# Decoder layer: self-attention, cross-attention with contextual positions, and routed experts

A Trainium2 kernel in raw Bass, and a series of changes to it. Each change is traced through the code, then its result is given.

The layer is built from separate builders, each with its own `ExitStack` of SBUF and PSUM buffers and semaphores and one block in which every engine has its own program. `build_self_attention` walks 256 pairs of 128-query tiles with slot `s` alternating by pair and `x` selecting the tile. The sync engine loads queries, keys and values, the tensor engine forms scores, transposes the probabilities and multiplies by the values, the scalar engine takes the exponential, and the vector engine finds row maxima and normalises. Inside the block, order between engines comes from counting semaphores, most of them with thresholds that are functions of the pair index. `open_block` gives semaphores their starting counts behind a barrier and clears them on exit.

## The kernel

This version passes the check below. Parts that the changes do not touch are left out, as marked.

~~~python
from contextlib import ExitStack
import concourse.bass as bass
from concourse import mybir
F32 = mybir.dt.float32
U32 = mybir.dt.uint32
ALU = mybir.AluOpType
ACT = mybir.ActivationFunctionType
AX = mybir.AxisListType
B, SEQ, D = 4, 1024, 512
ROWS = B * SEQ
ROW_TILES = ROWS // 128
KT = D // 128
HEADS, DH = 16, 32
A_HEADS = B * HEADS
A_SCALE = 8.0
E, H = 8, 64
N_LOADS = 15
EPS = 1e-5
D_HEAD = DH
NPOS = 64
QT = 128
LEVELS = [32, 16, 8, 4, 2]
NL = len(LEVELS)
PAD = 96
SCALE = 1.0 / float(DH) ** 0.5
def allocators(nc, ctx):
    sems = []
    def sb(name, shape, dt=F32):
        return ctx.enter_context(nc.sbuf_tensor(name, shape, dt))
    def ps(name, shape, dt=F32):
        return ctx.enter_context(nc.psum_tensor(name, shape, dt))
    def sem(name, at_first=0):
        sems.append((ctx.enter_context(nc.semaphore(name)), at_first))
        return sems[-1][0]
    return sb, ps, sem, sems
def open_block(nc, ctx, sems):
    def clear():
        for s, _ in sems:
            nc.gpsimd.sem_clear(s)
        nc.all_engine_barrier()
    for s, at_first in sems:
        if at_first:
            nc.gpsimd.sem_inc(s, at_first)
    nc.all_engine_barrier()
    ctx.callback(clear)
    return ctx.enter_context(nc.Block())
def slots(sem, name, at_first=1):
    return [sem(f"{name}{x}", at_first) for x in range(2)]
def dma_slots(sem, name):
    return slots(sem, name, 16)
def norm_buffers(sb, sem, name):
# ... lines 52 to 55 left out
    return t
def norm_measure(nc, dve, t, x, j, rows):
    nc.vector.bn_stats(t["stats"][x][:, :], rows).then_inc(t["s_stats"][x], 1)
    dve.wait_ge(t["s_stats"][x], j + 2)
    dve.sem_inc(t["s_held"], 1)
# ... lines 61 to 63 left out
def norm_root(nc, act, t, x, j):
    act.wait_ge(t["s_var"][x], j + 2)
    nc.scalar.activation(t["std"][x][:, :], t["mv"][x][:, 1:2], ACT.Sqrt).then_inc(t["s_std"][x], 1)
def norm_scale(nc, dve, t, x, j, out, rows):
    dve.wait_ge(t["s_std"][x], j + 2)
    nc.vector.reciprocal(t["rstd"][x][:, :], t["std"][x][:, :]).then_inc(t["s_rstd"][x], 1)
    dve.wait_ge(t["s_rstd"][x], j + 2)
    return nc.vector.tensor_scalar(out, rows, t["mv"][x][:, 0:1], t["rstd"][x][:, 0:1], ALU.subtract, ALU.mult)
def build_memory_projections(nc, ctx_t, wk_t, bk, wv_t, bv, k_heads, v_heads):
    with ExitStack() as ctx:
# ... lines 74 to 85 left out
        GROUPS = 16
        @block.sync
        def _(sp):
            for dst, src in ((wk, wk_t), (wv, wv_t)):
                sp.dma_start(dst[:, :, :], src.rearrange("(k p) n -> p k n", p=128)).then_inc(s_w, 16)
            for dst, src in ((bk_row, bk), (bv_row, bv)):
                sp.dma_start(dst[:, :], src.rearrange("(a n) -> a n", a=1)).then_inc(s_w, 16)
            with sp.Fori(0, B) as b:
                sp.wait_ge(s_used, b + 1)
                sp.dma_start(tokens[:, :, :], ctx_t[bass.ds(b, 1)].rearrange("a (k p) t -> (a p) k t", p=128))\
                    .then_inc(s_tokens, 16)
                for g in range(GROUPS):
                    n = g % 4
                    sp.wait_ge(s_sb[n], 4 * b + g // 4 + 2)
                    if g < 8:
                        f, half = g // 2, g % 2
                        dst = k_heads[bass.ds(b, 1), f * 128:(f + 1) * 128, half * 512:(half + 1) * 512]
                        sp.dma_start(dst.rearrange("a p t -> (a p) t"), out_sb[n][:, :]).then_inc(s_out[n], 16)
                    else:
                        dst = v_heads[bass.ds(b * HEADS, HEADS), :, g - 8, :]
                        sp.dma_start(dst.rearrange("h p d -> p h d"),
                                     out_sb[n][:, :].rearrange("p (h d) -> p h d", h=HEADS)).then_inc(s_out[n], 16)
            for n in range(4):
                sp.wait_ge(s_out[n], 16 * (4 * B + 1))
        @block.tensor
        def _(pe):
            pe.wait_ge(s_w, 64)
            pe.wait_ge(s_ones, 1)
            with pe.Fori(0, B) as b:
                pe.wait_ge(s_tokens, 16 * (b + 1))
                for g in range(GROUPS):
# ... lines 117 to 132 left out
                    mm.then_inc(s_acc[n], 1)
                pe.wait_ge(s_acc[(GROUPS - 1) % 4], 4 * (b + 1))
                pe.sem_inc(s_used, 1)
        def drain(eng, copy, mine):
# ... lines 137 to 143 left out
        def _(dve):
            nc.vector.memset(ones[:, :], 1.0).then_inc(s_ones, 1)
            drain(dve, nc.vector.tensor_copy, range(0, GROUPS, 2))
        @block.scalar
        def _(act):
            drain(act, nc.scalar.copy, range(1, GROUPS, 2))
        @block.gpsimd
        def _(pool):
            pass
def row_tile(a, j, x):
    return a[bass.ds((2 * j + x) * 128, 128), :]
def build_self_projections(nc, x_rows, wq, bq, wk, bk, wv, bv, xn_rows, q_heads, k_heads, v_heads, ident_dram):
    with ExitStack() as ctx:
        sb, ps, sem, sems = allocators(nc, ctx)
# ... lines 158 to 199 left out
        def _(dve):
            nc.vector.memset(ones[:, :], 1.0).then_inc(s_ones, 1)
            with dve.Fori(0, ROW_TILES // 2) as j:
                for x in range(2):
                    dve.wait_ge(s_x[x], 16 * (j + 2))
                    norm_measure(nc, dve, norm, x, j, xt[x][:, :])
                for x in range(2):
                    dve.wait_ge(s_xnout[x], 16 * (j + 1))
                    dve.wait_ge(s_turn[x], j + 1)
                    norm_scale(nc, dve, norm, x, j, xn[x][:, :], xt[x][:, :]).then_inc(s_xn[x], 1)
                for x in range(2):
                    dve.wait_ge(s_mm[x], j + 2)
                    dve.wait_ge(s_outk[x], 16 * (j + 1))
                    for c4 in range(4):
                        ins = nc.vector.tensor_copy(
                            qk_sb["k"][x][:, :, :, :].rearrange("d h (o c) r -> d o c h r", c=4)[:, :, c4],
                            out_ps["k"][x][c4 * DH:(c4 + 1) * DH, :].rearrange("p (o h r) -> p o h r", h=2, r=64))
                    ins.then_inc(s_evk[x], 1)
                    dve.wait_ge(s_outv[x], 16 * (j + 1))
                    nc.vector.tensor_copy(v_sb[x][:, :, :], out_ps["v"][x][:, :].rearrange("p (h n) -> p h n", h=2))\
                        .then_inc(s_evv[x], 1)
        @block.scalar
        def _(act):
            with act.Fori(0, ROW_TILES // 2) as j:
                for x in range(2):
                    norm_root(nc, act, norm, x, j)
                for x in range(2):
                    act.wait_ge(s_turn[x], j + 2)
                    act.wait_ge(s_mm[x], j + 1)
                    nc.scalar.copy(xT[x][:, :], turn_ps[x][:, :, :].rearrange("p k r -> p (k r)")).then_inc(s_xT[x], 1)
                for x in range(2):
                    act.wait_ge(s_mm[x], j + 2)
                    act.wait_ge(s_outq[x], 16 * (j + 1))
                    for c4 in range(4):
                        ins = nc.scalar.copy(
                            qk_sb["q"][x][:, :, :, :].rearrange("d h (o c) r -> d o c h r", c=4)[:, :, c4],
                            out_ps["q"][x][c4 * DH:(c4 + 1) * DH, :].rearrange("p (o h r) -> p o h r", h=2, r=64))
                    ins.then_inc(s_evq[x], 1)
        @block.tensor
        def _(pe):
            pe.wait_ge(s_w, 16 * 7)
            pe.wait_ge(s_ones, 1)
            with pe.Fori(0, ROW_TILES // 2) as j:
                for x in range(2):
                    pe.wait_ge(s_xn[x], j + 2)
                    pe.wait_ge(s_xT[x], j + 1)
                    for k in range(KT):
                        mm = nc.tensor.transpose(turn_ps[x][:, k, :], xn[x][:, k * 128:(k + 1) * 128], ident[:, :])
                    mm.then_inc(s_turn[x], 1)
                for x in range(2):
                    pe.wait_ge(s_xT[x], j + 2)
                    pe.wait_ge(s_evq[x], j + 1)
                    pe.wait_ge(s_evk[x], j + 1)
                    for n in "qk":
                        for o in range(4):
                            dst = out_ps[n][x][:, o * 128:(o + 1) * 128]
                            for k in range(KT):
                                nc.tensor.matmul(dst, w[n][:, k, o * 128:(o + 1) * 128], xT[x][:, k * 128:(k + 1) * 128],
                                                 start=(k == 0), stop=False)
                            nc.tensor.matmul(dst, brow[n][:, o * 128:(o + 1) * 128], ones[:, :], start=False, stop=True)
                    pe.wait_ge(s_evv[x], j + 1)
                    for h in range(2):
                        for odd in range(2):
                            dst = out_ps["v"][x][odd * 64:(odd + 1) * 64, h * 256:(h + 1) * 256]
                            for k in range(KT):
                                nc.tensor.matmul(dst, xT[x][:, k * 128 + h * 64:k * 128 + (h + 1) * 64],
                                                 w["v"][:, k, odd * 256:(odd + 1) * 256], start=(k == 0), stop=False)
                            mm = nc.tensor.matmul(dst, ones[:, 0:64], brow["v"][:, odd * 256:(odd + 1) * 256],
                                                  start=False, stop=True)
                    mm.then_inc(s_mm[x], 1)
        @block.gpsimd
        def _(pool):
            pass
def build_self_attention(nc, q_heads, k_heads, v_heads, reach, ident_dram):
    with ExitStack() as ctx:
        sb, ps, sem, sems = allocators(nc, ctx)
        ident = sb("a_ident", [128, 128])
        qs = [sb(f"a_q{s}", [DH, 2, QT]) for s in range(2)]
        ks = [sb(f"a_k{s}", [DH, SEQ]) for s in range(2)]
        vs = [sb(f"a_v{s}", [128, 8, DH]) for s in range(2)]
        probs = [sb(f"a_probs{x}", [128, SEQ]) for x in range(2)]
        pt = [sb(f"a_pt{x}", [128, 8, QT]) for x in range(2)]
        rowmax, bias, den, rden = ([sb(f"a_{n}{x}", [128, 1]) for x in range(2)] for n in ("max", "bias", "den", "rden"))
        o_sb = [sb(f"a_o{x}", [128, DH]) for x in range(2)]
        score_ps = [ps(f"a_score{x}", [128, 2, 512]) for x in range(2)]
        pt_ps = ps("a_ptps", [128, 8, QT])
        o_ps = [ps(f"a_ops{x}", [128, 512]) for x in range(2)]
        s_const = sem("a_const")
        s_qk, s_v = slots(sem, "a_qk", 0), slots(sem, "a_vload", 0)
        (s_scored, s_max, s_bias, s_exp, s_turned, s_kept_a, s_kept_d, s_pv, s_rden, s_norm) = (
            sem(f"a_s{n}") for n in ("scored", "max", "bias", "exp", "turned", "kept_a", "kept_d", "pv", "rden", "norm"))
        s_out = dma_slots(sem, "a_out")
        block = open_block(nc, ctx, sems)
        n_pairs = A_HEADS * 4
        last = n_pairs - 1
        def pairs(eng, step):
            step(0, 0)
            with eng.Fori(0, (n_pairs - 2) // 2) as j:
                step(2 * j + 1, 1)
                step(2 * j + 2, 0)
            step(last, 1)
        def early(i, n=1):
            return isinstance(i, int) and i < n
        @block.sync
        def _(sp):
            sp.dma_start(ident[:, :], ident_dram).then_inc(s_const, 16)
            def load(i, s):
                if not early(i, 2):
                    sp.wait_ge(s_scored, 2 * i - 2)
                head = i // 4
                sp.dma_start(qs[s][:, :, :], q_heads[bass.ds(head, 1), :, bass.ds((i % 4) * 2 * QT, 2 * QT)]
                             .rearrange("a d (x q) -> (a d) x q", x=2)).then_inc(s_qk[s], 16)
                sp.dma_start(ks[s][:, :], k_heads[bass.ds(head, 1)].rearrange("a d t -> (a d) t")).then_inc(s_qk[s], 16)
                if not early(i, 2):
                    sp.wait_ge(s_pv, 2 * i - 2)
                sp.dma_start(vs[s][:, :, :], v_heads[bass.ds(head, 1)].rearrange("a p c d -> (a p) c d")).then_inc(s_v[s], 16)
            pairs(sp, load)
        @block.tensor
        def _(pe):
            pe.wait_ge(s_const, 16)
            def scores(i, s, x):
                g = 2 * i + x
                if x == 0:
                    pe.wait_ge(s_qk[s], 32 * (i // 2 + 1))
                if not early(i):
                    pe.wait_ge(s_exp, g - 1)
                for n in range(2):
                    mm = nc.tensor.matmul(score_ps[x][:, n, :], qs[s][:, x, :], ks[s][:, n * 512:(n + 1) * 512],
                                          start=True, stop=True)
                mm.then_inc(s_scored, 1)
            def turn(i, x):
                g = 2 * i + x
                pe.wait_ge(s_exp, g + 1)
                if not early(g):
                    pe.wait_ge(s_kept_a, g)
                    pe.wait_ge(s_kept_d, g)
                for c in range(8):
                    mm = nc.tensor.transpose(pt_ps[:, c, :], probs[x][:, c * 128:(c + 1) * 128], ident[:, :])
                mm.then_inc(s_turned, 1)
            def values(i, s, x):
                g = 2 * i + x
                pe.wait_ge(s_kept_a, g + 1)
                pe.wait_ge(s_kept_d, g + 1)
                if x == 0:
                    pe.wait_ge(s_v[s], 16 * (i // 2 + 1))
                if x or not early(i):
                    pe.wait_ge(s_norm, g if x else g - 1)
                for c in range(8):
                    mm = nc.tensor.matmul(o_ps[x][:, 0:DH], pt[x][:, c, :], vs[s][:, c, :], start=(c == 0), stop=(c == 7))
                mm.then_inc(s_pv, 1)
            def step(i, s):
                first, final = early(i), isinstance(i, int) and i == last
                scores(i, s, 1)
                if not first:
                    values(i - 1, 1 - s, 1)
                turn(i, 0)
                if not final:
                    scores(i + 1, 1 - s, 0)
                values(i, s, 0)
                turn(i, 1)
            scores(0, 0, 0)
            pairs(pe, step)
            values(last, 1, 1)
        @block.vector
        def _(dve):
            def peak(i, x):
                g = 2 * i + x
                dve.wait_ge(s_scored, g + 1)
                nc.vector.tensor_reduce(rowmax[x][:, :], score_ps[x][:, :, :], AX.XY, ALU.max).then_inc(s_max, 1)
                if not early(i):
                    dve.wait_ge(s_exp, g - 1)
                dve.wait_ge(s_max, g + 1)
                nc.vector.tensor_scalar(bias[x][:, :], rowmax[x][:, :], -A_SCALE, None, ALU.mult).then_inc(s_bias, 1)
            def keep(i, x):
                g = 2 * i + x
                dve.wait_ge(s_turned, g + 1)
                if not early(i):
                    dve.wait_ge(s_pv, g - 1)
                nc.vector.tensor_copy(pt[x][:, 0:4, :], pt_ps[:, 0:4, :]).then_inc(s_kept_d, 1)
            def norm(i, x):
                g = 2 * i + x
                dve.wait_ge(s_exp, g + 1)
                if x or not early(i):
                    dve.wait_ge(s_norm, g if x else g - 1)
                nc.vector.reciprocal(rden[x][:, :], den[x][:, :]).then_inc(s_rden, 1)
                dve.wait_ge(s_pv, g + 1)
                dve.wait_ge(s_rden, g + 1)
                dve.wait_ge(s_out[x], 32 * i + 16)
                nc.vector.tensor_scalar(o_sb[x][:, :], o_ps[x][:, 0:DH], rden[x][:, 0:1], None, ALU.mult).then_inc(s_norm, 1)
            def step(i, s):
                first, final = early(i), isinstance(i, int) and i == last
                peak(i, 1)
                keep(i, 0)
                if not first:
                    norm(i - 1, 1)
                if not final:
                    peak(i + 1, 0)
                keep(i, 1)
                norm(i, 0)
            peak(0, 0)
            pairs(dve, step)
            norm(last, 1)
        @block.scalar
        def _(act):
            def expo(i, x):
                g = 2 * i + x
                act.wait_ge(s_bias, g + 1)
                if not early(i):
                    act.wait_ge(s_turned, g - 1)
                    act.wait_ge(s_rden, g - 1)
                nc.scalar.activation(probs[x][:, :], score_ps[x][:, :, :].rearrange("p a b -> p (a b)"), ACT.Exp,
                                     bias=bias[x][:, :], scale=A_SCALE, accum_out=den[x][:, :]).then_inc(s_exp, 1)
            def keep(i, x):
                g = 2 * i + x
                act.wait_ge(s_turned, g + 1)
                if not early(i):
                    act.wait_ge(s_pv, g - 1)
                nc.scalar.copy(pt[x][:, 4:8, :], pt_ps[:, 4:8, :]).then_inc(s_kept_a, 1)
            def send(i, x):
                g = 2 * i + x
                act.wait_ge(s_norm, g + 1)
                for half in range(2):
                    act.dma_start(reach(i, x, half), o_sb[x][half * 64:(half + 1) * 64, :]).then_inc(s_out[x], 16)
            def step(i, s):
                first, final = early(i), isinstance(i, int) and i == last
                expo(i, 1)
                keep(i, 0)
                if not first:
                    send(i - 1, 1)
                if not final:
                    expo(i + 1, 0)
                keep(i, 1)
                send(i, 0)
            expo(0, 0)
            pairs(act, step)
            send(last, 1)
            for x in range(2):
                act.wait_ge(s_out[x], 32 * n_pairs + 16)
        @block.gpsimd
        def _(pool):
            pass
def build_self_output(nc, ctx_rows, xn_rows, x_rows, wf, bf, wq_t, bq, x1_rows, q_heads, ident_dram):
    with ExitStack() as ctx:
        sb, ps, sem, sems = allocators(nc, ctx)
        w_f, w_q = sb("o_wf", [128, KT, D]), sb("o_wq", [128, KT, D])
        bf_row, bq_row = sb("o_bf", [1, D]), sb("o_bq", [1, D])
        ones, ident = sb("o_ones", [1, 128]), sb("o_ident", [128, 128])
        att, xn, xr, cn, cT, x1, x1n, x1T, q_sb = ([sb(f"o_{n}{x}", [128, D]) for x in range(2)] for n in (
            "att", "xn", "xr", "cn", "cT", "x1", "x1n", "x1T", "qsb"))
        turn_ps, f_ps, turn2_ps, q_ps = ([ps(f"o_{n}{x}", [128, KT, 128]) for x in range(2)] for n in ("tps", "fps", "t2ps", "qps"))
        s_w, s_ones = sem("o_w"), sem("o_ones")
        s_sum, s_cn, s_turn, s_cT, s_f, s_x1, s_x1n, s_turn2, s_x1T, s_q, s_qsb = (
            slots(sem, f"o_s{n}") for n in ("sum", "cn", "turn", "cT", "f", "x1", "x1n", "turn2", "x1T", "q", "qsb"))
        s_att, s_xr, s_x1out, s_qout = (dma_slots(sem, f"o_s{n}") for n in ("att", "xr", "x1out", "qout"))
        n1, n2 = norm_buffers(sb, sem, "o_n1"), norm_buffers(sb, sem, "o_n2")
        block = open_block(nc, ctx, sems)
        @block.sync
        def _(sp):
            sp.dma_start(ident[:, :], ident_dram).then_inc(s_w, 16)
            for dst, a in ((w_f, wf), (w_q, wq_t)):
                sp.dma_start(dst[:, :, :], a.rearrange("(k p) n -> p k n", p=128)).then_inc(s_w, 16)
            for dst, a in ((bf_row, bf), (bq_row, bq)):
                sp.dma_start(dst[:, :], a.rearrange("(a n) -> a n", a=1)).then_inc(s_w, 16)
            with sp.Fori(0, ROW_TILES // 2) as j:
                for x in range(2):
# ... lines 465 to 472 left out
                for x in range(2):
                    sp.wait_ge(s_qsb[x], j + 2)
                    t = 2 * j + x
                    dst = q_heads[bass.ds(t // 8, 1), :, bass.ds((t % 8) * 128, 128)]
                    sp.dma_start(dst.rearrange("a (o p) t -> (a p) o t", p=128),
                                 q_sb[x][:, :].rearrange("p (o t) -> p o t", o=4)).then_inc(s_qout[x], 16)
# ... lines 479 to 482 left out
        def _(dve):
            nc.vector.memset(ones[:, :], 1.0).then_inc(s_ones, 1)
            with dve.Fori(0, ROW_TILES // 2) as j:
                for x in range(2):
                    dve.wait_ge(s_att[x], 32 * (j + 1) + 16)
                    nc.vector.tensor_tensor(att[x][:, :], att[x][:, :], xn[x][:, :], ALU.add).then_inc(s_sum[x], 1)
                    dve.wait_ge(s_sum[x], j + 2)
                    norm_measure(nc, dve, n1, x, j, att[x][:, :])
                for x in range(2):
                    dve.wait_ge(s_turn[x], j + 1)
                    norm_scale(nc, dve, n1, x, j, cn[x][:, :], att[x][:, :]).then_inc(s_cn[x], 1)
                for x in range(2):
                    dve.wait_ge(s_f[x], j + 2)
                    dve.wait_ge(s_xr[x], 16 * (j + 2))
                    dve.wait_ge(s_x1out[x], 16 * (j + 1))
                    nc.vector.tensor_tensor(x1[x][:, :], f_ps[x][:, :, :].rearrange("p k n -> p (k n)"), xr[x][:, :], ALU.add)\
                        .then_inc(s_x1[x], 1)
                    dve.wait_ge(s_x1[x], j + 2)
                    norm_measure(nc, dve, n2, x, j, x1[x][:, :])
                for x in range(2):
                    dve.wait_ge(s_turn2[x], j + 1)
                    norm_scale(nc, dve, n2, x, j, x1n[x][:, :], x1[x][:, :]).then_inc(s_x1n[x], 1)
        @block.scalar
        def _(act):
            with act.Fori(0, ROW_TILES // 2) as j:
                for x in range(2):
                    norm_root(nc, act, n1, x, j)
                for x in range(2):
                    act.wait_ge(s_turn[x], j + 2)
                    act.wait_ge(s_f[x], j + 1)
                    nc.scalar.copy(cT[x][:, :], turn_ps[x][:, :, :].rearrange("p k r -> p (k r)")).then_inc(s_cT[x], 1)
                for x in range(2):
                    norm_root(nc, act, n2, x, j)
                for x in range(2):
                    act.wait_ge(s_turn2[x], j + 2)
                    act.wait_ge(s_q[x], j + 1)
                    nc.scalar.copy(x1T[x][:, :], turn2_ps[x][:, :, :].rearrange("p k r -> p (k r)")).then_inc(s_x1T[x], 1)
                for x in range(2):
                    act.wait_ge(s_q[x], j + 2)
                    act.wait_ge(s_qout[x], 16 * (j + 1))
                    nc.scalar.copy(q_sb[x][:, :], q_ps[x][:, :, :].rearrange("p o t -> p (o t)")).then_inc(s_qsb[x], 1)
        @block.tensor
        def _(pe):
            pe.wait_ge(s_w, 16 * 5)
            pe.wait_ge(s_ones, 1)
            with pe.Fori(0, ROW_TILES // 2) as j:
# ... lines 529 to 534 left out
                for x in range(2):
# ... lines 536 to 538 left out
                    for k in range(KT):
                        nc.tensor.matmul(dst, cT[x][:, k * 128:(k + 1) * 128], w_f[:, k, :], start=(k == 0), stop=False)
                    nc.tensor.matmul(dst, ones[:, :], bf_row[:, :], start=False, stop=True).then_inc(s_f[x], 1)
                for x in range(2):
                    pe.wait_ge(s_x1n[x], j + 2)
# ... lines 544 to 557 left out
        @block.gpsimd
        def _(pool):
            pass
def build_cope_attention(nc, n_pairs, q_heads, k_heads, v_heads, pos_emb, reach, ident_dram):
    with ExitStack() as ctx:
# ... lines 563 to 623 left out
        last = n_pairs - 1
        def pairs(eng, step):
            step(0, 0)
            step(1, 1)
            with eng.Fori(1, n_pairs // 2 - 1) as j:
                step(2 * j, 0)
                step(2 * j + 1, 1)
            step(last - 1, 0)
            step(last, 1)
        def early(i, n=1):
            return isinstance(i, int) and i < n
# ... lines 635 to 641 left out
        def _(sp):
            sp.dma_start(ident[:, :], ident_dram).then_inc(s_const, 16)
            sp.dma_start(emb[:, :], pos_emb).then_inc(s_const, 16)
            def load_queries(i, s):
                if not early(i, 2):
                    sp.wait_ge(s_scored, 2 * i - 2)
                head = i // 4
                sp.dma_start(qs[s][:, :, :], q_heads[bass.ds(head, 1), :, bass.ds((i % 4) * 2 * QT, 2 * QT)]
                             .rearrange("a d (x q) -> (a d) x q", x=2)).then_inc(s_qk[s], 16)
                sp.dma_start(ks[s][:, :], k_heads[bass.ds(head, 1)].rearrange("a d t -> (a d) t")).then_inc(s_qk[s], 16)
            def load_values(i, s):
                if not early(i, 2):
                    sp.wait_ge(s_pv, 2 * i - 1)
                sp.dma_start(vs[s][:, :, :], v_heads[bass.ds(i // 4, 1)].rearrange("a p c d -> (a p) c d")).then_inc(s_v[s], 16)
            def step(i, s):
                if not (isinstance(i, int) and i == last):
                    load_queries(i + 1, 1 - s)
                load_values(i, s)
            load_queries(0, 0)
            pairs(sp, step)
        @block.tensor
        def _(pe):
            pe.wait_ge(s_const, 32)
            def scores(i, s, x):
                g = 2 * i + x
                if x == 0:
                    pe.wait_ge(s_qk[s], 32 * (i // 2 + 1))
                if not early(g):
                    pe.wait_ge(s_taken, g)
                for n in range(2):
                    mm = nc.tensor.matmul(score_ps[:, n, :], qs[s][:, x, :], ks[s][:, n * 512:(n + 1) * 512],
                                          start=True, stop=True)
                mm = nc.tensor.matmul(table_ps[:, 0:NPOS], qs[s][:, x, :], emb[:, :], start=True, stop=True)
                mm.then_inc(s_scored, 1)
            def turn(i, s, x):
                g = 2 * i + x
                pe.wait_ge(s_exp[x], i + 2)
                pe.wait_ge(s_ptcopy, g + 1)
                for c in range(8):
                    mm = nc.tensor.transpose(pt_ps[:, c, :], probs[x][:, c * 128:(c + 1) * 128], ident[:, :])
                mm.then_inc(s_turned, 1)
            def values(i, s, x):
# ... lines 684 to 693 left out
                mm.then_inc(s_pv, 1)
            def step(i, s):
                final = isinstance(i, int) and i == last
                for x in range(2):
# ... lines 698 to 710 left out
        def _(act):
            def take_gate(i, x):
                g = 2 * i + x
                act.wait_ge(s_scored, g + 1)
                if not early(i):
                    act.wait_ge(s_scan, g - 1)
# ... lines 717 to 726 left out
            def spread(i, l, x):
# ... lines 728 to 736 left out
                if l == 0:
                    if early(i) and x == 0:
                        act.wait_ge(s_pad, 5)
                    src = table[x][:, 0:2 * b].unsqueeze(1).to_broadcast([128, SEQ // b, 2 * b])
                    nc.scalar.activation(out, src, ACT.Copy).then_inc(s_copy, 1)
                else:
                    src = window(l - 1, x)[:, :, 0:2 * b].unsqueeze(2).to_broadcast([128, SEQ // b // 2, 2, 2 * b])
                    nc.scalar.activation(out.rearrange("p (j s) e -> p j s e", s=2), src, ACT.Copy).then_inc(s_copy, 1)
            def past(i, x):
                act.wait_ge(s_w, 2 * i + x + 1)
# ... lines 747 to 754 left out
            def keep(i, x):
                g = 2 * i + x
                act.wait_ge(s_turned, g + 1)
                act.wait_ge(s_pv, g + 1)
                nc.scalar.activation(pt[:, :, :], pt_ps[:, :, :], ACT.Copy).then_inc(s_ptcopy, 1)
            def norm(i, x):
                g = 2 * i + x
                act.wait_ge(s_pv, 2 * i + 3)
                act.wait_ge(s_rden[x], i + 2)
                act.wait_ge(s_out[x], 16 * (i + 1))
                nc.scalar.activation(o_sb[x][:, :], o_ps[:, x * D_HEAD:(x + 1) * D_HEAD], ACT.Copy, scale=rden[x][:, :])\
                    .then_inc(s_norm[x], 1)
                act.wait_ge(s_norm[x], i + 2)
                act.dma_start(reach(i, x), o_sb[x][:, :]).then_inc(s_out[x], 16)
            def step(i, s):
                final = isinstance(i, int) and i == last
                for l in range(NL):
                    for x in range(2):
                        spread(i, l, x)
                    if l == 0 and not early(i):
                        for x in range(2):
                            past(i - 1, x)
                    if l == 1 and not early(i, 2):
                        for x in range(2):
                            expo(i - 2, x)
                    if l in (2, 3) and not early(i, 2):
                        keep(i - 2, l - 2)
                    if l == 3 and not final:
                        take_gate(i + 1, 0)
                        take_logits(i + 1, 1 - s, 0)
                if not early(i, 2):
                    for x in range(2):
                        norm(i - 2, x)
                if not final:
                    take_gate(i + 1, 1)
                    take_logits(i + 1, 1 - s, 1)
            for x in range(2):
                take_gate(0, x)
                take_logits(0, 0, x)
            pairs(act, step)
            for x in range(2):
                past(last, x)
            for i in (last - 1, last):
                for x in range(2):
                    expo(i, x)
                for x in range(2):
                    keep(i, x)
                for x in range(2):
                    norm(i, x)
            for x in range(2):
                act.wait_ge(s_out[x], 16 * (n_pairs + 1))
        @block.vector
        def _(dve):
# ... lines 808 to 827 left out
            def half_mask(i, s, l, x):
# ... lines 829 to 843 left out
                else:
                    dve.wait_ge(s_base[x], (NL - 1) * i + l)
                    nc.vector.scalar_tensor_tensor(
                        out=mask_ps[:, 0:n].rearrange("p (j s) -> p j s", s=2), in0=starts(s, l, x)[:, :, :, 0], scalar=float(b),
                        in1=base[x][l - 1][:, :].unsqueeze(2).to_broadcast([128, n // 2, 2]),
                        op0=ALU.subtract, op1=ALU.is_ge).then_inc(s_mask[x], 1)
            def base1(i, l, x):
                b = LEVELS[l]
# ... lines 852 to 862 left out
            def end_mask(i, s, l, x):
                b = LEVELS[l]
                dve.wait_ge(s_pick, 2 * NL * i + 2 * l + x)
                nc.vector.scalar_tensor_tensor(
                    out=mask_ps[:, 512:512 + SEQ // b // 2], in0=starts(s, l, x)[:, :, 1, 0], scalar=float(2 * b),
                    in1=base[x][l - 1][:, :], op0=ALU.subtract, op1=ALU.is_ge).then_inc(s_mask2[x], 1)
            def base2(i, l, x):
                b, at = LEVELS[l], (NL - 1) * i + l
                dve.wait_ge(s_base1[x], at)
                dve.wait_ge(s_mask2[x], at)
                nc.vector.scalar_tensor_tensor(
                    out=halves(l, x)[:, :, 1], in0=mask_ps[:, 512:512 + SEQ // b // 2], scalar=float(b), in1=halves(l, x)[:, :, 1],
                    op0=ALU.mult, op1=ALU.add).then_inc(s_leaf if l == NL - 1 else s_base[x], 1)
            def pick1(i, l, x):
                b = LEVELS[l]
# ... lines 878 to 924 left out
            def recip(i, x):
# ... lines 926 to 928 left out
                nc.vector.reciprocal(rden[x][:, :], den[x][:, :]).then_inc(s_rden[x], 1)
            def step(i, s):
                for x in range(2):
                    positions(i, s, x)
# ... lines 933 to 950 left out
        @block.gpsimd
        def _(pool):
            half = [128, SEQ // 2, 2]
            def distance(i, s, x):
                g = 2 * i + x
                pool.wait_ge(s_leaf, g + 1)
                if not early(i):
                    pool.wait_ge(s_z, g - 1)
                nc.gpsimd.tensor_tensor(interp[x][:, :, :], pos[s][x][:, :].rearrange("p (j s) -> p j s", s=2),
                                        base[x][NL - 1][:, :].unsqueeze(2).to_broadcast(half), ALU.subtract).then_inc(s_w, 1)
            def bends(i, x):
                g = 2 * i + x
                v = window(NL - 1, x)
                pool.wait_ge(s_pick, 2 * NL * i + 2 * (NL - 1) + x + 1)
                nc.gpsimd.tensor_tensor(slope[x][:, :, :], v[:, :, 1:4], v[:, :, 0:3], ALU.subtract).then_inc(s_pool, 1)
                pool.wait_ge(s_pool, 6 * g + 1)
                nc.gpsimd.tensor_tensor(bend[x][:, :, :], slope[x][:, :, 1:3], slope[x][:, :, 0:2], ALU.subtract)\
                    .then_inc(s_pool, 1)
            def weigh(i, x):
                g = 2 * i + x
                v = window(NL - 1, x)
                pool.wait_ge(s_past, g + 1)
                nc.gpsimd.tensor_tensor(interp[x][:, :, :], interp[x][:, :, :], slope[x][:, :, 0:1].to_broadcast(half), ALU.mult)\
                    .then_inc(s_pool, 1)
                pool.wait_ge(s_pool, 6 * g + 3)
                nc.gpsimd.tensor_tensor(interp[x][:, :, :], interp[x][:, :, :], v[:, :, 0:1].to_broadcast(half), ALU.add)\
                    .then_inc(s_start, 1)
                nc.gpsimd.tensor_tensor(past1[x][:, :, :], past1[x][:, :, :], bend[x][:, :, 0:1].to_broadcast(half), ALU.mult)\
                    .then_inc(s_pool, 1)
                nc.gpsimd.tensor_tensor(past2[x][:, :], past2[x][:, :], bend[x][:, :, 1], ALU.mult).then_inc(s_pool, 1)
                pool.wait_ge(s_start, g + 1)
                pool.wait_ge(s_pool, 6 * g + 5)
                nc.gpsimd.tensor_tensor(interp[x][:, :, :], interp[x][:, :, :], past1[x][:, :, :], ALU.add).then_inc(s_pool, 1)
                pool.wait_ge(s_pool, 6 * g + 6)
                nc.gpsimd.tensor_tensor(interp[x][:, :, 1], interp[x][:, :, 1], past2[x][:, :], ALU.add).then_inc(s_cope, 1)
            def step(i, s):
                distance(i, s, 0)
                bends(i, 0)
# ... lines 989 to 993 left out
def build_cross_output(nc, att_rows, x1_rows, wo_t, bo, ln_g, ln_b, x2_rows, z_t, z_sums, ident_dram):
    with ExitStack() as ctx:
# ... lines 996 to 1010 left out
        PER = ROW_TILES // B // 2
        @block.sync
        def _(sp):
# ... lines 1014 to 1018 left out
            with sp.Fori(0, B) as b:
# ... lines 1020 to 1034 left out
                sp.wait_ge(s_added[1], (b + 1) * PER + 1)
                sp.dma_start(z_sums[bass.ds(b, 1)].rearrange("a p n -> (a p) n"), zsum[:, :]).then_inc(s_sumout, 16)
            for s in (s_x2out, s_zout):
                for x in range(2):
# ... lines 1039 to 1076 left out
        def _(act):
            with act.Fori(0, ROW_TILES // 2) as j:
                for x in range(2):
                    act.wait_ge(s_turn[x], j + 2)
                    act.wait_ge(s_f[x], j + 1)
                    nc.scalar.copy(aT[x][:, :], turn_ps[x][:, :, :].rearrange("p k r -> p (k r)")).then_inc(s_aT[x], 1)
                for n in (n1, n2):
                    for x in range(2):
                        norm_root(nc, act, n, x, j)
                for x in range(2):
                    act.wait_ge(s_turn2[x], j + 2)
                    act.wait_ge(s_zout[x], 16 * (j + 1))
                    nc.scalar.copy(zT[x][:, :], turn2_ps[x][:, :, :].rearrange("p k r -> p (k r)")).then_inc(s_zT[x], 1)
        @block.tensor
        def _(pe):
            pe.wait_ge(s_w, 16 * 5)
            pe.wait_ge(s_ones, 1)
            with pe.Fori(0, ROW_TILES // 2) as j:
# ... lines 1095 to 1100 left out
                for x in range(2):
# ... lines 1102 to 1104 left out
                    for k in range(KT):
                        nc.tensor.matmul(dst, aT[x][:, k * 128:(k + 1) * 128], w_o[:, k, :], start=(k == 0), stop=False)
                    nc.tensor.matmul(dst, ones[:, :], bo_row[:, :], start=False, stop=True).then_inc(s_f[x], 1)
                for x in range(2):
                    pe.wait_ge(s_z[x], j + 2)
# ... lines 1110 to 1113 left out
        @block.gpsimd
        def _(pool):
            pass
def build_experts(nc, z_sums, bn_g, bn_b, bn_mean, bn_var, wr, br, w_down, b_down, w_up, b_up, z_t, x2_rows, out_rows, ident_dram):
    with ExitStack() as ctx:
# ... lines 1119 to 1147 left out
        HALVES = SEQ // 512
        @block.sync
        def _(sp):
            one = lambda a: a.rearrange("(a n) -> a n", a=1)
            with nc.allow_non_contiguous_dma(reason="vectors of 512 as columns"):
# ... lines 1153 to 1158 left out
                for dst, src in loads:
                    sp.dma_start(dst, src).then_inc(s_in, 16)
                assert len(loads) == N_LOADS
            for b in range(B):
# ... lines 1163 to 1178 left out
        @block.gpsimd
        def _(pool):
            nc.gpsimd.iota(order[:, :], pattern=[[-1, E]], base=E, channel_multiplier=0,
                           allow_small_or_imprecise_dtypes=True).then_inc(s_order, 1)
        steps = {}
        @block.vector
        def _(dve):
# ... lines 1186 to 1192 left out
            dve.wait_ge(s_in, 16 * N_LOADS)
            nc.vector.tensor_scalar(rstd[:, :], cols[:, 3, :], EPS, None, ALU.add).then_inc(s_dve, 1)
            finished("var")
            dve.wait_ge(s_act, 1)
            nc.vector.reciprocal(rstd[:, :], rstd[:, :]).then_inc(s_dve, 1)
            finished()
            nc.vector.tensor_tensor(rstd[:, :], rstd[:, :], cols[:, 0, :], ALU.mult).then_inc(s_dve, 1)
            finished()
            dve.wait_ge(s_pe, 1)
# ... lines 1202 to 1204 left out
            for k in range(KT):
                nc.vector.tensor_scalar(norm_col[:, k, :], mean_col[:, k, :], cols[:, 2, k:k + 1], rstd[:, k:k + 1],
                                            ALU.subtract, ALU.mult).then_inc(s_dve, 1)
                finished()
                nc.vector.tensor_scalar(norm_col[:, k, :], norm_col[:, k, :], cols[:, 1, k:k + 1], None, ALU.add).then_inc(s_dve, 1)
                finished("norm")
            dve.wait_ge(s_pe, 2)
# ... lines 1212 to 1262 left out
        def _(act):
            act.wait_ge(s_dve, steps["var"])
            nc.scalar.activation(rstd[:, :], rstd[:, :], ACT.Sqrt).then_inc(s_act, 1)
            act.wait_ge(s_dve, steps["negmx"])
            nc.scalar.activation(ex[:, :], logits[:, :], ACT.Exp, bias=negmx[:, :], accum_out=total[:, :]).then_inc(s_act, 1)
            for b in range(B):
                act.wait_ge(s_dve, steps[f"weights{b}"])
                for n in range(HALVES):
                    act.wait_ge(s_h[n], b + 1)
                    if b:
                        act.wait_ge(s_y[3], 2 * (b - 1) + n + 1)
                    nc.scalar.activation(h_sb[n][:, :], h_ps[n][0:H, :], ACT.Relu, bias=bd_b[:, b:b + 1]).then_inc(s_hsb[n], 1)
        @block.tensor
        def _(pe):
# ... lines 1277 to 1284 left out
            for k in range(KT):
                nc.tensor.matmul(misc_ps[0:B, 0:E], norm_col[:, k, :], wr_sb[:, k, :], start=(k == 0), stop=False)
            nc.tensor.matmul(misc_ps[0:B, 0:E], ones[0:1, 0:B], br_row[:, :], start=False, stop=True).then_inc(s_pe, 1)
            pe.wait_ge(s_dve, steps["placed"])
            for b in range(B):
                nc.tensor.matmul(mean_ps[0:E, b * 128:(b + 1) * 128], placed[:, b, 0:E], ones[0:B, :], start=True, stop=True)
            nc.tensor.matmul(misc_ps[:, 64:64 + B * (E + 1)], ones[0:B, :], placed[:, :, :].rearrange("p b e -> p (b e)"),
                             start=True, stop=True).then_inc(s_pe, 1)
            pe.wait_ge(s_dve, steps["rowpick"])
            for b in range(B):
# ... lines 1295 to 1301 left out
                for n in range(HALVES):
                    pe.wait_ge(s_hsb[n], b + 1)
                    for c in range(4):
                        pe.wait_ge(s_ysb[c], 2 * b + n)
                        nc.tensor.matmul(y_ps[c][:, :], h_sb[n][:, c * 128:(c + 1) * 128], wu_b[b][:, :], start=True, stop=False)
                        nc.tensor.matmul(y_ps[c][:, :], row_pick[:, b, :], bu[:, :], start=False, stop=True).then_inc(s_y[c], 1)
def build_decoder_layer(nc, a):
    def scratch(name, shape):
        return nc.dram_tensor(name, shape, F32).ap()
# ... lines 1311 to 1351 left out
def kernel(**inputs):
# ... lines 1353 to 1357 left out
    aps = {k: nc.dram_tensor(f"in_{k}", v.shape, mybir.dt.from_np(v.dtype), kind="ExternalInput").ap() for k, v in given.items()}
    aps["out"] = nc.dram_tensor("out_0", (B, SEQ, D), F32, kind="ExternalOutput").ap()
# ... lines 1360 to 1363 left out
~~~

## The check

Each version is built for the chip and then run in the instruction-level simulator with its race detector on. The run must end, and the outputs must be finite and agree with the reference within bounds. A version can fail by a data race (a PSUM bank conflict among them), a semaphore race, a deadlock, NaN or inf, wrong values, a read of memory that it has not written, or a refusal by the build. The simulator fills memory that was never written with NaN and refuses most reads of bytes that still belong to an earlier tile.

## Change 1, to the kernel above

~~~diff
--- before.py
+++ after.py
@@ -3,6 +3,7 @@
 from concourse import mybir
 F32 = mybir.dt.float32
 U32 = mybir.dt.uint32
+BF16 = mybir.dt.bfloat16
 ALU = mybir.AluOpType
 ACT = mybir.ActivationFunctionType
 AX = mybir.AxisListType
@@ -274,8 +275,15 @@
     with ExitStack() as ctx:
         sb, ps, sem, sems = allocators(nc, ctx)
         ident = sb("a_ident", [128, 128])
-        qs = [sb(f"a_q{s}", [DH, 2, QT]) for s in range(2)]
-        ks = [sb(f"a_k{s}", [DH, SEQ]) for s in range(2)]
+        GROUPS = 3
+        STACK = GROUPS * DH
+        qs = [sb(f"a_q{s}", [STACK, 2, QT]) for s in range(2)]
+        ks = [sb(f"a_k{s}", [STACK, SEQ]) for s in range(2)]
+        q_all = [sb(f"a_qall{s}", [STACK, 2, QT], BF16) for s in range(2)]
+        q_top = [sb(f"a_qtop{s}", [STACK, 2, QT], BF16) for s in range(2)]
+        k_high = [sb(f"a_khigh{s}", [STACK, SEQ], BF16) for s in range(2)]
+        k_rest = [sb(f"a_krest{s}", [STACK, SEQ], BF16) for s in range(2)]
+        q_left, k_left = sb("a_qleft", [STACK, 2, QT]), sb("a_kleft", [STACK, SEQ])
         vs = [sb(f"a_v{s}", [128, 8, DH]) for s in range(2)]
         probs = [sb(f"a_probs{x}", [128, SEQ]) for x in range(2)]
         pt = [sb(f"a_pt{x}", [128, 8, QT]) for x in range(2)]
@@ -289,6 +297,7 @@
         (s_scored, s_max, s_bias, s_exp, s_turned, s_kept_a, s_kept_d, s_pv, s_rden, s_norm) = (
             sem(f"a_s{n}") for n in ("scored", "max", "bias", "exp", "turned", "kept_a", "kept_d", "pv", "rden", "norm"))
         s_out = dma_slots(sem, "a_out")
+        s_split, s_part, s_held = sem("a_split"), sem("a_part"), sem("a_held")
         block = open_block(nc, ctx, sems)
         n_pairs = A_HEADS * 4
         last = n_pairs - 1
@@ -305,11 +314,14 @@
             sp.dma_start(ident[:, :], ident_dram).then_inc(s_const, 16)
             def load(i, s):
                 if not early(i, 2):
-                    sp.wait_ge(s_scored, 2 * i - 2)
+                    sp.wait_ge(s_split, i - 1)
                 head = i // 4
-                sp.dma_start(qs[s][:, :, :], q_heads[bass.ds(head, 1), :, bass.ds((i % 4) * 2 * QT, 2 * QT)]
-                             .rearrange("a d (x q) -> (a d) x q", x=2)).then_inc(s_qk[s], 16)
-                sp.dma_start(ks[s][:, :], k_heads[bass.ds(head, 1)].rearrange("a d t -> (a d) t")).then_inc(s_qk[s], 16)
+                for g in range(GROUPS):
+                    sp.dma_start(qs[s][g * DH:(g + 1) * DH, :, :],
+                                 q_heads[bass.ds(head, 1), :, bass.ds((i % 4) * 2 * QT, 2 * QT)]
+                                 .rearrange("a d (x q) -> (a d) x q", x=2)).then_inc(s_qk[s], 16)
+                    sp.dma_start(ks[s][g * DH:(g + 1) * DH, :], k_heads[bass.ds(head, 1)].rearrange("a d t -> (a d) t"))\
+                        .then_inc(s_qk[s], 16)
                 if not early(i, 2):
                     sp.wait_ge(s_pv, 2 * i - 2)
                 sp.dma_start(vs[s][:, :, :], v_heads[bass.ds(head, 1)].rearrange("a p c d -> (a p) c d")).then_inc(s_v[s], 16)
@@ -320,12 +332,13 @@
             def scores(i, s, x):
                 g = 2 * i + x
                 if x == 0:
-                    pe.wait_ge(s_qk[s], 32 * (i // 2 + 1))
+                    pe.wait_ge(s_split, i + 1)
                 if not early(i):
                     pe.wait_ge(s_exp, g - 1)
                 for n in range(2):
-                    mm = nc.tensor.matmul(score_ps[x][:, n, :], qs[s][:, x, :], ks[s][:, n * 512:(n + 1) * 512],
-                                          start=True, stop=True)
+                    cols = slice(n * 512, (n + 1) * 512)
+                    nc.tensor.matmul(score_ps[x][:, n, :], q_all[s][:, x, :], k_high[s][:, cols], start=True, stop=False)
+                    mm = nc.tensor.matmul(score_ps[x][:, n, :], q_top[s][:, x, :], k_rest[s][:, cols], start=False, stop=True)
                 mm.then_inc(s_scored, 1)
             def turn(i, x):
                 g = 2 * i + x
@@ -437,7 +450,32 @@
                 act.wait_ge(s_out[x], 32 * n_pairs + 16)
         @block.gpsimd
         def _(pool):
-            pass
+            PARTS = 10
+            def split(i, s):
+                q0, q1, q2 = (slice(g * DH, (g + 1) * DH) for g in range(GROUPS))
+                pool.wait_ge(s_qk[s], 32 * GROUPS * (i // 2 + 1))
+                if not early(i, 2):
+                    pool.wait_ge(s_scored, 2 * i - 2)
+                if not early(i):
+                    pool.wait_ge(s_split, i)
+                pool.sem_inc(s_held, 1)
+                nc.gpsimd.tensor_copy(q_top[s][:, :, :], qs[s][:, :, :]).then_inc(s_part, 1)
+                nc.gpsimd.tensor_copy(k_high[s][:, :], ks[s][:, :]).then_inc(s_part, 1)
+                pool.wait_ge(s_part, PARTS * i + 2)
+                nc.gpsimd.tensor_tensor(q_left[:, :, :], qs[s][:, :, :], q_top[s][:, :, :], ALU.subtract).then_inc(s_part, 1)
+                nc.gpsimd.tensor_tensor(k_left[:, :], ks[s][:, :], k_high[s][:, :], ALU.subtract).then_inc(s_part, 1)
+                pool.wait_ge(s_part, PARTS * i + 4)
+                pool.sem_inc(s_held, 1)
+                nc.gpsimd.tensor_copy(q_all[s][q0], q_top[s][q0]).then_inc(s_part, 1)
+                nc.gpsimd.tensor_copy(q_all[s][q1], q_left[q1]).then_inc(s_part, 1)
+                nc.gpsimd.tensor_copy(q_top[s][q1], q_left[q1]).then_inc(s_part, 1)
+                nc.gpsimd.tensor_copy(q_all[s][q2], q_left[q2]).then_inc(s_part, 1)
+                nc.gpsimd.tensor_copy(k_rest[s][:, :], k_left[:, :]).then_inc(s_part, 1)
+                pool.wait_ge(s_part, PARTS * i + 9)
+                nc.gpsimd.tensor_tensor(q_all[s][q2], q_left[q2], q_all[s][q2], ALU.subtract).then_inc(s_part, 1)
+                pool.wait_ge(s_part, PARTS * i + 10)
+                nc.gpsimd.tensor_tensor(k_rest[s][q2, :], k_left[q2, :], k_rest[s][q2, :], ALU.subtract).then_inc(s_split, 1)
+            pairs(pool, split)
 def build_self_output(nc, ctx_rows, xn_rows, x_rows, wf, bf, wq_t, bq, x1_rows, q_heads, ident_dram):
     with ExitStack() as ctx:
         sb, ps, sem, sems = allocators(nc, ctx)
~~~

The change has GpSimd split `qs` and `ks`, now loaded three times over 96 partitions, into bf16 parts, and forms each score from two accumulating bf16 matmuls. Two things are to be checked: whether the waits on `s_part` order every `split` instruction after the ones whose output it reads or overwrites, and whether `q_all`, `k_high`, `q_top` and `k_rest` together supply each needed partial product exactly once.

`split` raises `s_part` ten times per pair: two high copies, two subtractions, five copies, one subtraction. Waits at `PARTS * i + 2`, `+ 4`, `+ 9` and `+ 10` order every read of a result. None stands among the five copies. `nc.gpsimd.tensor_copy(q_top[s][q1], q_left[q1])` starts at partition 32; with shares counted from an instruction's first partition, Q7 core 0 reads partitions 32-47. `nc.gpsimd.tensor_copy(k_rest[s][:, :], k_left[:, :])` starts at 0, so core 2 reads 32-47.

The Trainium skill's GPSIMD reference states that consecutive Pool instructions are no barrier between the cores. Core 2 has no share in the 32-partition copies, so it can begin the `k_rest` copy while core 0 still reads `q_left`. Two cores then read the same sixteen partitions unordered, which can corrupt data on the chip.

Of the nine possible products, the three smallest, middle with low, low with middle and low with low, are left out. `q_all` holds high, middle and low q against `k_high`; `q_top` holds high, middle, high against middle, middle, low in `k_rest`. Six products appear once each, so the data race decides.

Verdict: it fails with a data race.

Result: the version failed with a data race.

~~~text
RaceCondition: Serialization hazard (Pool instruction with Q7 core 0 reading SBUF partitions 32-47 then Pool instruction with Q7 core 2 reading SBUF partitions 32-47): the earlier instruction is Pool instruction #12 and engine Pool is only synchronized with Pool instructions through #9 when the current instruction issues; two Q7 cores both reading, or both writing, the same 16 SBUF partitions at the same time can corrupt data and hang the Pool engine (seen on trn2 hardware). Make the Pool engine wait for the earlier instruction's completion before it issues the current one.
Earlier instruction:
I-1688 :  PL TensorCopy out=[dt.bfloat16@a_qtop0_set+8192:[[256, 32], [1, 256]]] in=[dt.float32@a_qleft_set+8192:[[256, 32], [1, 256]]]  update:S[a_part]++1
Current instruction:
[cut]
~~~

## Change 2, to the kernel above

~~~diff
--- before.py
+++ after.py
@@ -3,6 +3,7 @@
 from concourse import mybir
 F32 = mybir.dt.float32
 U32 = mybir.dt.uint32
+BF16 = mybir.dt.bfloat16
 ALU = mybir.AluOpType
 ACT = mybir.ActivationFunctionType
 AX = mybir.AxisListType
@@ -274,8 +275,15 @@
     with ExitStack() as ctx:
         sb, ps, sem, sems = allocators(nc, ctx)
         ident = sb("a_ident", [128, 128])
-        qs = [sb(f"a_q{s}", [DH, 2, QT]) for s in range(2)]
-        ks = [sb(f"a_k{s}", [DH, SEQ]) for s in range(2)]
+        GROUPS = 3
+        STACK = GROUPS * DH
+        qs = [sb(f"a_q{s}", [STACK, 2, QT]) for s in range(2)]
+        ks = [sb(f"a_k{s}", [STACK, SEQ]) for s in range(2)]
+        q_all = [sb(f"a_qall{s}", [STACK, 2, QT], BF16) for s in range(2)]
+        q_top = [sb(f"a_qtop{s}", [STACK, 2, QT], BF16) for s in range(2)]
+        k_high = [sb(f"a_khigh{s}", [STACK, SEQ], BF16) for s in range(2)]
+        k_rest = [sb(f"a_krest{s}", [STACK, SEQ], BF16) for s in range(2)]
+        q_left, k_left = sb("a_qleft", [STACK, 2, QT]), sb("a_kleft", [STACK, SEQ])
         vs = [sb(f"a_v{s}", [128, 8, DH]) for s in range(2)]
         probs = [sb(f"a_probs{x}", [128, SEQ]) for x in range(2)]
         pt = [sb(f"a_pt{x}", [128, 8, QT]) for x in range(2)]
@@ -289,6 +297,7 @@
         (s_scored, s_max, s_bias, s_exp, s_turned, s_kept_a, s_kept_d, s_pv, s_rden, s_norm) = (
             sem(f"a_s{n}") for n in ("scored", "max", "bias", "exp", "turned", "kept_a", "kept_d", "pv", "rden", "norm"))
         s_out = dma_slots(sem, "a_out")
+        s_split, s_part, s_held = sem("a_split"), sem("a_part"), sem("a_held")
         block = open_block(nc, ctx, sems)
         n_pairs = A_HEADS * 4
         last = n_pairs - 1
@@ -305,11 +314,14 @@
             sp.dma_start(ident[:, :], ident_dram).then_inc(s_const, 16)
             def load(i, s):
                 if not early(i, 2):
-                    sp.wait_ge(s_scored, 2 * i - 2)
+                    sp.wait_ge(s_split, i - 1)
                 head = i // 4
-                sp.dma_start(qs[s][:, :, :], q_heads[bass.ds(head, 1), :, bass.ds((i % 4) * 2 * QT, 2 * QT)]
-                             .rearrange("a d (x q) -> (a d) x q", x=2)).then_inc(s_qk[s], 16)
-                sp.dma_start(ks[s][:, :], k_heads[bass.ds(head, 1)].rearrange("a d t -> (a d) t")).then_inc(s_qk[s], 16)
+                for g in range(GROUPS):
+                    sp.dma_start(qs[s][g * DH:(g + 1) * DH, :, :],
+                                 q_heads[bass.ds(head, 1), :, bass.ds((i % 4) * 2 * QT, 2 * QT)]
+                                 .rearrange("a d (x q) -> (a d) x q", x=2)).then_inc(s_qk[s], 16)
+                    sp.dma_start(ks[s][g * DH:(g + 1) * DH, :], k_heads[bass.ds(head, 1)].rearrange("a d t -> (a d) t"))\
+                        .then_inc(s_qk[s], 16)
                 if not early(i, 2):
                     sp.wait_ge(s_pv, 2 * i - 2)
                 sp.dma_start(vs[s][:, :, :], v_heads[bass.ds(head, 1)].rearrange("a p c d -> (a p) c d")).then_inc(s_v[s], 16)
@@ -320,12 +332,13 @@
             def scores(i, s, x):
                 g = 2 * i + x
                 if x == 0:
-                    pe.wait_ge(s_qk[s], 32 * (i // 2 + 1))
+                    pe.wait_ge(s_split, i + 1)
                 if not early(i):
                     pe.wait_ge(s_exp, g - 1)
                 for n in range(2):
-                    mm = nc.tensor.matmul(score_ps[x][:, n, :], qs[s][:, x, :], ks[s][:, n * 512:(n + 1) * 512],
-                                          start=True, stop=True)
+                    cols = slice(n * 512, (n + 1) * 512)
+                    nc.tensor.matmul(score_ps[x][:, n, :], q_all[s][:, x, :], k_high[s][:, cols], start=True, stop=False)
+                    mm = nc.tensor.matmul(score_ps[x][:, n, :], q_top[s][:, x, :], k_rest[s][:, cols], start=False, stop=True)
                 mm.then_inc(s_scored, 1)
             def turn(i, x):
                 g = 2 * i + x
@@ -437,7 +450,35 @@
                 act.wait_ge(s_out[x], 32 * n_pairs + 16)
         @block.gpsimd
         def _(pool):
-            pass
+            PARTS = 10
+            def split(i, s):
+                q0, q1, q2 = (slice(g * DH, (g + 1) * DH) for g in range(GROUPS))
+                pool.wait_ge(s_qk[s], 32 * GROUPS * (i // 2 + 1))
+                if not early(i, 2):
+                    pool.wait_ge(s_scored, 2 * i - 2)
+                if not early(i):
+                    pool.wait_ge(s_split, i)
+                pool.sem_inc(s_held, 1)
+                nc.gpsimd.tensor_copy(q_top[s][:, :, :], qs[s][:, :, :]).then_inc(s_part, 1)
+                nc.gpsimd.tensor_copy(k_high[s][:, :], ks[s][:, :]).then_inc(s_part, 1)
+                pool.wait_ge(s_part, PARTS * i + 2)
+                nc.gpsimd.tensor_tensor(q_left[:, :, :], qs[s][:, :, :], q_top[s][:, :, :], ALU.subtract).then_inc(s_part, 1)
+                nc.gpsimd.tensor_tensor(k_left[:, :], ks[s][:, :], k_high[s][:, :], ALU.subtract).then_inc(s_part, 1)
+                pool.wait_ge(s_part, PARTS * i + 4)
+                pool.sem_inc(s_held, 1)
+                nc.gpsimd.tensor_copy(k_rest[s][:, :], k_left[:, :]).then_inc(s_part, 1)
+                pool.wait_ge(s_part, PARTS * i + 5)
+                pool.sem_inc(s_held, 1)
+                nc.gpsimd.tensor_copy(q_all[s][q0], q_top[s][q0]).then_inc(s_part, 1)
+                for step, (out, rows) in enumerate(((q_all, q1), (q_top, q1), (q_all, q2))):
+                    pool.wait_ge(s_part, PARTS * i + 6 + step)
+                    pool.sem_inc(s_held, 1)
+                    nc.gpsimd.tensor_copy(out[s][rows], q_left[rows]).then_inc(s_part, 1)
+                pool.wait_ge(s_part, PARTS * i + 9)
+                nc.gpsimd.tensor_tensor(q_all[s][q2], q_left[q2], q_all[s][q2], ALU.subtract).then_inc(s_part, 1)
+                pool.wait_ge(s_part, PARTS * i + 10)
+                nc.gpsimd.tensor_tensor(k_rest[s][q2, :], k_left[q2, :], k_rest[s][q2, :], ALU.subtract).then_inc(s_split, 1)
+            pairs(pool, split)
 def build_self_output(nc, ctx_rows, xn_rows, x_rows, wf, bf, wq_t, bq, x1_rows, q_heads, ident_dram):
     with ExitStack() as ctx:
         sb, ps, sem, sems = allocators(nc, ctx)
~~~

The change splits thrice-loaded `qs` and `ks` into bf16 parts on GpSimd, with separate waits between the partial copies, and scores with two accumulating bf16 matmuls. Two things are to be checked: whether the `s_part` thresholds in `split` match the increments issued before each wait, and whether `s_split` and `s_scored` keep `load` and `split` from overwriting a slot that is still being read.

Per pair, two high copies precede the wait for `PARTS * i + 2`, two subtractions the wait for 4, the `k_rest` copy the wait for 5, and the `q_all[s][q0]` copy brings 6. In the loop `6 + step` is 6, 7 and 8, ahead of the copies that bring 7, 8 and 9. The waits for 9 and 10 stand on either side of the `q_all` subtraction. Each threshold equals the increments issued before it. Only the first four instructions run in couples, and each couple covers the same 96 partitions from 0.

Slot `s` is the parity of `i`. `load(i, s)` refills `qs[s]` and `ks[s]` once `s_split` reaches `i - 1`, when `split(i - 2)`, their only reader, is done. `split(i, s)` rewrites the bf16 slot once `s_scored` reaches `2 * i - 2`, the increment of the last matmul of `scores(i - 2, s, 1)`; the Trainium skill's TensorE page says matmuls complete in program order. The single `q_left` and `k_left` are guarded by `pool.wait_ge(s_split, i)`. No slot is overwritten under a reader.

Verdict: it passes the check.

Result: the version passed the check.

## Change 3, on top of change 2

~~~diff
--- before.py
+++ after.py
@@ -297,7 +297,8 @@
         (s_scored, s_max, s_bias, s_exp, s_turned, s_kept_a, s_kept_d, s_pv, s_rden, s_norm) = (
             sem(f"a_s{n}") for n in ("scored", "max", "bias", "exp", "turned", "kept_a", "kept_d", "pv", "rden", "norm"))
         s_out = dma_slots(sem, "a_out")
-        s_split, s_part, s_held = sem("a_split"), sem("a_part"), sem("a_held")
+        s_split_q, s_part_q, s_held = sem("a_split_q"), sem("a_part_q"), sem("a_held")
+        s_split_k, s_part_k = sem("a_split_k"), sem("a_part_k")
         block = open_block(nc, ctx, sems)
         n_pairs = A_HEADS * 4
         last = n_pairs - 1
@@ -314,7 +315,8 @@
             sp.dma_start(ident[:, :], ident_dram).then_inc(s_const, 16)
             def load(i, s):
                 if not early(i, 2):
-                    sp.wait_ge(s_split, i - 1)
+                    sp.wait_ge(s_split_q, i - 1)
+                    sp.wait_ge(s_split_k, i - 1)
                 head = i // 4
                 for g in range(GROUPS):
                     sp.dma_start(qs[s][g * DH:(g + 1) * DH, :, :],
@@ -332,7 +334,8 @@
             def scores(i, s, x):
                 g = 2 * i + x
                 if x == 0:
-                    pe.wait_ge(s_split, i + 1)
+                    pe.wait_ge(s_split_q, i + 1)
+                    pe.wait_ge(s_split_k, i + 1)
                 if not early(i):
                     pe.wait_ge(s_exp, g - 1)
                 for n in range(2):
@@ -375,6 +378,21 @@
             values(last, 1, 1)
         @block.vector
         def _(dve):
+            def split_keys(i, s):
+                low = slice(2 * DH, 3 * DH)
+                dve.wait_ge(s_qk[s], 32 * GROUPS * (i // 2 + 1))
+                if not early(i, 2):
+                    dve.wait_ge(s_scored, 2 * i - 2)
+                if not early(i):
+                    dve.wait_ge(s_split_k, i)
+                nc.vector.tensor_copy(k_high[s][:, :], ks[s][:, :]).then_inc(s_part_k, 1)
+                dve.wait_ge(s_part_k, 3 * i + 1)
+                nc.vector.tensor_tensor(k_left[:, :], ks[s][:, :], k_high[s][:, :], ALU.subtract).then_inc(s_part_k, 1)
+                dve.wait_ge(s_part_k, 3 * i + 2)
+                nc.vector.tensor_copy(k_rest[s][:, :], k_left[:, :]).then_inc(s_part_k, 1)
+                dve.wait_ge(s_part_k, 3 * i + 3)
+                nc.vector.tensor_tensor(k_rest[s][low, :], k_left[low, :], k_rest[s][low, :], ALU.subtract)\
+                    .then_inc(s_split_k, 1)
             def peak(i, x):
                 g = 2 * i + x
                 dve.wait_ge(s_scored, g + 1)
@@ -402,6 +420,8 @@
             def step(i, s):
                 first, final = early(i), isinstance(i, int) and i == last
                 peak(i, 1)
+                if not final:
+                    split_keys(i + 1, 1 - s)
                 keep(i, 0)
                 if not first:
                     norm(i - 1, 1)
@@ -409,6 +429,7 @@
                     peak(i + 1, 0)
                 keep(i, 1)
                 norm(i, 0)
+            split_keys(0, 0)
             peak(0, 0)
             pairs(dve, step)
             norm(last, 1)
@@ -450,35 +471,31 @@
                 act.wait_ge(s_out[x], 32 * n_pairs + 16)
         @block.gpsimd
         def _(pool):
-            PARTS = 10
-            def split(i, s):
+            PARTS = 6
+            def split_queries(i, s):
                 q0, q1, q2 = (slice(g * DH, (g + 1) * DH) for g in range(GROUPS))
                 pool.wait_ge(s_qk[s], 32 * GROUPS * (i // 2 + 1))
                 if not early(i, 2):
                     pool.wait_ge(s_scored, 2 * i - 2)
                 if not early(i):
-                    pool.wait_ge(s_split, i)
+                    pool.wait_ge(s_split_q, i)
                 pool.sem_inc(s_held, 1)
-                nc.gpsimd.tensor_copy(q_top[s][:, :, :], qs[s][:, :, :]).then_inc(s_part, 1)
-                nc.gpsimd.tensor_copy(k_high[s][:, :], ks[s][:, :]).then_inc(s_part, 1)
-                pool.wait_ge(s_part, PARTS * i + 2)
-                nc.gpsimd.tensor_tensor(q_left[:, :, :], qs[s][:, :, :], q_top[s][:, :, :], ALU.subtract).then_inc(s_part, 1)
-                nc.gpsimd.tensor_tensor(k_left[:, :], ks[s][:, :], k_high[s][:, :], ALU.subtract).then_inc(s_part, 1)
-                pool.wait_ge(s_part, PARTS * i + 4)
+                nc.gpsimd.tensor_copy(q_top[s][:, :, :], qs[s][:, :, :]).then_inc(s_part_q, 1)
+                pool.wait_ge(s_part_q, PARTS * i + 1)
+                nc.gpsimd.tensor_tensor(q_left[:, :, :], qs[s][:, :, :], q_top[s][:, :, :], ALU.subtract).then_inc(s_part_q, 1)
+                pool.wait_ge(s_part_q, PARTS * i + 2)
                 pool.sem_inc(s_held, 1)
-                nc.gpsimd.tensor_copy(k_rest[s][:, :], k_left[:, :]).then_inc(s_part, 1)
-                pool.wait_ge(s_part, PARTS * i + 5)
+                nc.gpsimd.tensor_copy(q_all[s][:, :, :], q_left[:, :, :]).then_inc(s_part_q, 1)
+                for step, (out, rows, src) in enumerate(((q_top, q1, q_left), (q_all, q0, q_top))):
+                    pool.wait_ge(s_part_q, PARTS * i + 3 + step)
+                    pool.sem_inc(s_held, 1)
+                    nc.gpsimd.tensor_copy(out[s][rows], (src if src is q_left else src[s])[rows]).then_inc(s_part_q, 1)
+                pool.wait_ge(s_part_q, PARTS * i + 5)
+                nc.gpsimd.tensor_tensor(q_left[q2], q_left[q2], q_all[s][q2], ALU.subtract).then_inc(s_part_q, 1)
+                pool.wait_ge(s_part_q, PARTS * i + 6)
                 pool.sem_inc(s_held, 1)
-                nc.gpsimd.tensor_copy(q_all[s][q0], q_top[s][q0]).then_inc(s_part, 1)
-                for step, (out, rows) in enumerate(((q_all, q1), (q_top, q1), (q_all, q2))):
-                    pool.wait_ge(s_part, PARTS * i + 6 + step)
-                    pool.sem_inc(s_held, 1)
-                    nc.gpsimd.tensor_copy(out[s][rows], q_left[rows]).then_inc(s_part, 1)
-                pool.wait_ge(s_part, PARTS * i + 9)
-                nc.gpsimd.tensor_tensor(q_all[s][q2], q_left[q2], q_all[s][q2], ALU.subtract).then_inc(s_part, 1)
-                pool.wait_ge(s_part, PARTS * i + 10)
-                nc.gpsimd.tensor_tensor(k_rest[s][q2, :], k_left[q2, :], k_rest[s][q2, :], ALU.subtract).then_inc(s_split, 1)
-            pairs(pool, split)
+                nc.gpsimd.tensor_copy(q_all[s][q2], q_left[q2]).then_inc(s_split_q, 1)
+            pairs(pool, split_queries)
 def build_self_output(nc, ctx_rows, xn_rows, x_rows, wf, bf, wq_t, bq, x1_rows, q_heads, ident_dram):
     with ExitStack() as ctx:
         sb, ps, sem, sems = allocators(nc, ctx)
~~~

The change moves the key split to the vector engine as `split_keys`, leaves `split_queries` on GpSimd, and gives each its own semaphores. Two things are to be checked: whether `split_keys(i + 1, 1 - s)`, placed before `keep(i, 0)`, waits only on work that can finish without later vector instructions, and whether `load` and `scores` wait for both `s_split_q` and `s_split_k` at the right counts.

In the vector engine's `step(i, s)`, `peak(i, 1)` first waits for `s_scored` at `2 * i + 2`. `split_keys(i + 1, 1 - s)` then needs `s_scored` at `2 * i`, already passed, `s_split_k` at `i + 1`, raised by the previous key split, and six DMAs of `load(i + 1, 1 - s)`. On the sync queue that load stands behind a wait for `s_pv` at `2 * i - 2`, the count of `values(i - 2, s, 1)`, whose `keep(i - 2, 1)` and `norm(i - 2, 0)` lie in vector step `i - 2`. The load's own waits, for `s_split_q` and `s_split_k` at `i`, are for the splits of pair `i - 1`, of which the key split also lies in vector step `i - 2`. Nothing awaited lies behind the split.

Each split raises its own semaphore once. `load(i, s)` waits for both at `i - 1`, when the splits of pair `i - 2`, the only readers of `qs[s]` and `ks[s]`, are done. `scores` waits for both at `i + 1`, the count after the splits of pair `i`. Inside, `s_part_k` advances three per pair and `s_part_q` six, matching `3 * i` and `PARTS = 6`, so each partial result is complete before it is read.

Verdict: it passes the check.

Result: the version passed the check.

## Change 4, on top of change 2

~~~diff
--- before.py
+++ after.py
@@ -332,7 +332,7 @@
             def scores(i, s, x):
                 g = 2 * i + x
                 if x == 0:
-                    pe.wait_ge(s_split, i + 1)
+                    pe.wait_ge(s_qk[s], 32 * (i // 2 + 1))
                 if not early(i):
                     pe.wait_ge(s_exp, g - 1)
                 for n in range(2):
~~~

The change makes `scores` in the self-attention wait on `s_qk[s]` at `32 * (i // 2 + 1)` in place of `s_split` at `i + 1`. Two things are to be checked: whether `q_all`, `q_top`, `k_high` and `k_rest` are fully written by `split` before the matmuls read them, and whether the threshold on `s_qk[s]` agrees with the six DMAs that each `load` counts there.

`split` on GpSimd is the only writer of the four bf16 buffers. `split(0, 0)` starts when `s_qk[0]` reaches `32 * GROUPS`, which is 96, and its first write to `q_all[0]` comes after further waits for `s_part` at 2, 4 and 5. On the tensor engine `scores(0, 0, 0)` waits for `s_qk[0]` at 32 only; `early(i)` drops the wait on `s_exp`, and `s_const` concerns the identity, whose DMA is issued ahead of the loads. The first matmul reads `q_all[0]`. No line places it after `split`, so it issues while GpSimd is still waiting for the loads or working through the earlier parts. It reads bytes that this builder has not written.

Each `load` issues six DMAs that add 16 each, so `s_qk[s]` grows by 96 per load. The threshold grows by 32 per load, and pair 2 asks for 64, which load 0 alone exceeds. That is a second fault, but the unwritten read is met first, at the first matmul of the first tile.

Verdict: it reads memory that it has not written, or goes out of bounds.

Result: the version read memory that it had not written, or went out of bounds.

~~~text
RuntimeError: Attempt to read data for sbuf tensor a_qall0 (id: 49) accessed memory that's potentially conflicting with
  - s_wk (line 30, 
~~~

## Change 5, on top of change 3

~~~diff
--- before.py
+++ after.py
@@ -339,9 +339,8 @@
                 if not early(i):
                     pe.wait_ge(s_exp, g - 1)
                 for n in range(2):
-                    cols = slice(n * 512, (n + 1) * 512)
-                    nc.tensor.matmul(score_ps[x][:, n, :], q_all[s][:, x, :], k_high[s][:, cols], start=True, stop=False)
-                    mm = nc.tensor.matmul(score_ps[x][:, n, :], q_top[s][:, x, :], k_rest[s][:, cols], start=False, stop=True)
+                    mm = nc.tensor.matmul(score_ps[x][:, n, :], qs[s][:, x, :], ks[s][:, n * 512:(n + 1) * 512],
+                                          start=True, stop=True)
                 mm.then_inc(s_scored, 1)
             def turn(i, x):
                 g = 2 * i + x
~~~

The change makes `scores` multiply the fp32 `qs[s]` and `ks[s]` in one matmul per half, leaving the bf16 splits and their waits in place. Two things are to be checked: whether the contraction over all `STACK` partitions yields each query-key product the intended number of times, and whether `load` refills `qs` and `ks` only after the matmuls have read them.

`load` puts the same 32 rows of a head into each of three groups, `qs[s][g * DH:(g + 1) * DH, :, :]` and likewise for `ks`. One fp32 matmul over `STACK`, 96 partitions, adds each query-key product three times. `expo` still applies `scale=A_SCALE`, so the softmax would be taken of scores three times too large. That fault shows only when outputs are compared.

In the version it starts from, only the two splits read `qs[s]` and `ks[s]`, so `load(i, s)` waits for `s_split_q` and `s_split_k` at `i - 1` and never for `s_scored`. Now `scores` reads them too. `load(2, 0)` waits for both counts at 1, and `scores(0, 0, 0)` waits for the same two counts at 1. The wait on `s_pv` in `load(1, 1)` is for 0. Once the splits of pair 0 are done, the sync engine issues its DMA into `qs[0]` while the tensor engine starts the matmuls that read `qs[0]`. Nothing orders that write after that read, which is a data race early in the run.

Verdict: it fails with a data race.

Result: the version failed with a data race.

~~~text
RaceCondition: Single-core race (core 0)
WRITE(a_q0) without proper synchronization with prior op READ(a_q0) which is PE instruction #2370, but this WRITE is only synchronized with PE instructions through #2368. The current op is SDMA packets on HWDGE queue of SP (qSPDynamicHW) engines 0,1,2,3,4,5,6,7,8,9,10,11,12,13,14,15 (#254 on engine 0).
Prior Instruction I-1026 :  PE Matmult out=[dt.float32@a_score0_set+512:[[1024, 128], [1, 512]]] in=[dt.float32@a_k0_set+512:[[1024, 96], [1, 512]], dt.float32@a_q0_set:[[256, 96], [1, 128]]] start_tensor_calc=True stop_tensor_calc=True tile_size=(128, 128) tile_position=(0, 0)  update:S[a_sscored]++1
[cut]
~~~
